# A change to a kernel

A Trainium2 kernel in raw Bass. Each change is traced through the code before it is run; then its result is given, and at the end why.

## The inputs

The reference program's inputs, by name, type and shape:

~~~text
x: float32 [8, 256, 256]
ctx_1024: float32 [8, 77, 256]
L0_attn_Wq: float32 [256, 16, 64]
L0_attn_Wkv_down: float32 [256, 64]
L0_attn_Wk_up: float32 [64, 16, 64]
L0_attn_Wv_up: float32 [64, 16, 64]
L0_attn_Wout: float32 [16, 64, 256]
L0_xattn_q_w: float32 [256, 256]
L0_xattn_q_b: float32 [256]
L0_xattn_kv_w: float32 [512, 256]
L0_xattn_kv_b: float32 [512]
L0_xattn_qn_w: float32 [16]
L0_xattn_qn_b: float32 [16]
L0_xattn_kn_w: float32 [16]
L0_xattn_kn_b: float32 [16]
L0_xattn_out_w: float32 [256, 256]
L0_xattn_out_b: float32 [256]
L0_ffn_gate_w: float32 [8, 256]
L0_ffn_w_gate: float32 [8, 1024, 256]
L0_ffn_w_up: float32 [8, 1024, 256]
L0_ffn_w_down: float32 [8, 256, 1024]
L1_attn_wq: float32 [256, 1024]
L1_attn_wk: float32 [256, 1024]
L1_attn_wv: float32 [256, 1024]
L1_attn_wo: float32 [1024, 256]
L1_attn_rel_emb: float32 [32, 16]
L1_xattn_Wq: float32 [256, 256]
L1_xattn_Wkv: float32 [512, 256]
L1_xattn_Wout: float32 [256, 256]
L1_xattn_bout: float32 [256]
L1_ffn_norm1_w: float32 [256]
L1_ffn_norm2_w: float32 [256]
L1_ffn_wq: float32 [256, 256]
L1_ffn_wk: float32 [256, 256]
L1_ffn_wv: float32 [256, 256]
L1_ffn_wo: float32 [256, 256]
L1_ffn_router_w: float32 [256, 8]
L1_ffn_sh_gate: float32 [256, 512]
L1_ffn_sh_up: float32 [256, 512]
L1_ffn_sh_down: float32 [512, 256]
L1_ffn_e_gate: float32 [8, 256, 512]
L1_ffn_e_up: float32 [8, 256, 512]
L1_ffn_e_down: float32 [8, 512, 256]
~~~

## The kernel

This version passes the check below. Parts that the changes do not touch are left out, as marked.

~~~python
from contextlib import ExitStack
import concourse.bass as bass
from concourse import mybir
F32 = mybir.dt.float32
F32R = mybir.dt.float32r
BF16 = mybir.dt.bfloat16
I32 = mybir.dt.int32
U32 = mybir.dt.uint32
ALU = mybir.AluOpType
ACT = mybir.ActivationFunctionType
AX_X = mybir.AxisListType.X
P = 128
B = 8
S = 256
D = 256
H = 16
TT = S // P
KD = D // P
NT = B * TT
# ... lines 20 to 22 left out
LN_EPS = 1e-5
# ... lines 24 to 26 left out
EULER = 2.718281828459045
def bcast(ap, axis, n):
    ap = ap.unsqueeze(axis)
    shape = list(ap.shape)
    shape[axis] = n
    return ap.broadcast_to(shape)
# ... lines 33 to 41 left out
class Chain:
    def __init__(self, eng, sem, before):
        self.eng, self.sem, self.before, self.n = eng, sem, before, 0
    def done(self, ins):
        ins.then_inc(self.sem, 1)
        self.n += 1
    def wait(self):
        self.eng.wait_ge(self.sem, self.before + self.n)
    def __call__(self, ins):
        self.done(ins)
        self.wait()
def make_constants(nc, ctx):
    ident = ctx.enter_context(nc.sbuf_tensor("ident", [P, P], F32))
# ... lines 55 to 58 left out
    sums = nc.dram_tensor("moe_sums", [B * S + P, D], F32).ap()
    zeroed = ctx.enter_context(nc.semaphore("const_zeroed"))
    made = ctx.enter_context(nc.semaphore("const_made"))
# ... lines 62 to 80 left out
    ident = consts[0]
# ... lines 82 to 94 left out
        def sb(n, shape, dt=F32):
            return ctx.enter_context(nc.sbuf_tensor(f"{name}_{n}", shape, dt))
        sem = Semaphores(nc, name)
        ctx.callback(sem.close)
        xb = sb("xb", [P, RX, TT, D])
        xT = sb("xT", [P, 2, KD, S], F32R)
        cb = sb("cb", [P, CT, D])
        cT = sb("cT", [P, 2, KD, KB + 2], F32R)
        raw = sb("raw", [P, KD, 3 * D])
# ... lines 104 to 109 left out
        top = sb("top", [P, 2, TT, P])
        pT = sb("pT", [P, 2, 4, S])
        ones = sb("ones", [P, 2, 2, HD])
# ... lines 113 to 119 left out
        stats = sb("stats", [P, TT, 6])
        mv = sb("mv", [P, TT, 2])
        rstd = sb("rstd", [P, TT])
# ... lines 123 to 155 left out
        w_centred, w_high, w_ready = sem("w_centred"), sem("w_high"), sem("w_ready")
        w_zeroed = sem("w_zeroed")
        zeroed, rows_set, halves, c_zeroed = sem("zeroed"), sem("rows_set"), sem("halves"), sem("c_zeroed")
# ... lines 159 to 164 left out
        ln_step, rs_asked, rs_done = sem("ln_step"), sem("rs_asked"), sem("rs_done")
# ... lines 166 to 172 left out
        block = ctx.enter_context(nc.Block())
# ... lines 174 to 217 left out
        def bank(what, b):
            return psF[:, NUMBER[what, b] % NF, :]
# ... lines 220 to 759 left out
                dve.tensor_tensor(q, bank(("top",), n)[:, 0:S], q, ALU.add).then_inc(q_shifted, 1)
# ... lines 761 to 885 left out
def narrow_stage(nc, name, kind, consts, x_in, x_out, w, extra_out=None):
    ident = consts[0]
# ... lines 888 to 900 left out
    with ExitStack() as ctx:
        def sb(n, shape, dt=F32):
            return ctx.enter_context(nc.sbuf_tensor(f"{name}_{n}", shape, dt))
        sem = Semaphores(nc, name)
        ctx.callback(sem.close)
        xb = sb("xb", [P, RX, TT, D])
        xT = sb("xT", [P, 2, KD, S], F32R)
        raw = sb("raw", [P, KD, 3 * D])
# ... lines 909 to 913 left out
        top = sb("top", [P, 2, TT, P])
        pT = sb("pT", [P, 2, 4, KT * S])
        ones = sb("ones", [P, 2, 2, HD])
# ... lines 917 to 921 left out
        stats = sb("stats", [P, TT, 6])
        mv = sb("mv", [P, TT, 2])
        rstd = sb("rstd", [P, TT])
# ... lines 925 to 961 left out
            xs = sb("xs", [P, TT, D])
# ... lines 963 to 965 left out
            base = sb("base", [P, TT, D])
        psS = ctx.enter_context(nc.psum_tensor(f"{name}_psS", [P, 2 if ctxed else 4, 512], F32))
# ... lines 968 to 970 left out
        w_in, w_scaled, w_high, w_ready = sem("w_in"), sem("w_scaled"), sem("w_high"), sem("w_ready")
        zeroed, rows_set, halves, c_zeroed = sem("zeroed"), sem("rows_set"), sem("halves"), sem("c_zeroed")
# ... lines 973 to 980 left out
        ln_step, rs_asked, rs_done = sem("ln_step"), sem("rs_asked"), sem("rs_done")
# ... lines 982 to 990 left out
        block = ctx.enter_context(nc.Block())
# ... lines 992 to 1023 left out
        def bank(what, b):
            return psF[:, NUMBER[what, b] % NF, :]
# ... lines 1026 to 1584 left out
                dve.tensor_tensor(q, bank(("top",), n)[:, 0:S], q, ALU.add).then_inc(q_shifted, 1)
# ... lines 1586 to 1688 left out
def wide_stage(nc, name, kind, consts, x_in, x_out, w):
    ident, ident_bf, mask_bf = consts[:3]
# ... lines 1691 to 1698 left out
    RX = 4
    RP = 3
    with ExitStack() as ctx:
        def sb(n, shape, dt=F32):
            return ctx.enter_context(nc.sbuf_tensor(f"{name}_{n}", shape, dt))
        sem = Semaphores(nc, name)
        ctx.callback(sem.close)
        xb = sb("xb", [P, RX, TT, D])
        xT = sb("xT", [P, 2, KD, S], F32R)
        probs = sb("probs", [P, RP, 2, PW])
        nmx = sb("nmx", [P, RP, 2, TT])
        sums = sb("sums", [P, RP, 2, TT])
# ... lines 1711 to 1716 left out
        stats = sb("stats", [P, TT, 6])
        mv = sb("mv", [P, TT, 2])
        rstd = sb("rstd", [P, TT])
# ... lines 1720 to 1730 left out
            wd = sb("wd", [P, 2, KD, P], F32R)
# ... lines 1732 to 1746 left out
            bias = sb("bias", [P, H, 3 * P])
# ... lines 1748 to 1757 left out
        psS = ctx.enter_context(nc.psum_tensor(f"{name}_psS", [P, 4, 512], F32))
# ... lines 1759 to 1773 left out
        ln_step, rs_asked, rs_done, halves = sem("ln_step"), sem("rs_asked"), sem("rs_done"), sem("halves")
        x_ready, x_stored = sem("x_ready"), sem("x_stored")
        block = ctx.enter_context(nc.Block())
# ... lines 1777 to 1989 left out
            def turn(g):
                pe.wait_ge(p_norm, g + 1)
                if g:
                    pe.wait_ge(t_taken, g)
                for j in range(2):
                    for k in range(BLOCKS):
                        at = k if latent else 2 * (k % 2) + k // 2
                        for r in range(2):
                            q = slice(64 * r, 64 * r + 64)
                            n = (j * BLOCKS + k) * 64
                            last = pe.transpose(psT[:, r, n:n + 64], probs[q, g % RP, j, at * P:(at + 1) * P], ident[q, q])
                last.then_inc(t_ready, 1)
# ... lines 2002 to 2120 left out
        def _(dve):
            if latent:
# ... lines 2123 to 2127 left out
                for quarter in range(4):
# ... lines 2129 to 2131 left out
                    ins = dve.tensor_tensor(dst[:, 1, :], psS[:, quarter, :], dst[:, 0, :], ALU.subtract)
# ... lines 2133 to 2137 left out
            else:
                for n, k in ((0, "q"), (1, "k")):
                    dve.wait_ge(pre_high, n + 1)
                    dve.tensor_tensor(wqkv[k][:, 1, :, :].rearrange("p a b -> p (a b)"), raw[k],
                                      wqkv[k][:, 0, :, :].rearrange("p a b -> p (a b)"), ALU.subtract).then_inc(lowered[n], 1)
            def set_bias():
                for h in range(H):
                    dve.wait_ge(pre_ready, h + 2)
                    dve.tensor_copy(bias[:, h, :], psT[:, h % 2, 0:3 * P]).then_inc(bias_made, 1)
            def row_max(g):
                r, slot = g % RP, 2 * (g % 2)
# ... lines 2149 to 2164 left out
            def inverse(g):
                r = g % RP
                dve.wait_ge(p_exp, g + 1)
                dve.reciprocal(rinv[:, r, :, :].rearrange("p h t -> p (h t)"),
                               sums[:, r, :, :].rearrange("p h t -> p (h t)")).then_inc(r_ready, 1)
# ... lines 2170 to 2175 left out
            def out_low(g):
                dve.wait_ge(o_high, g + 1)
                dve.tensor_tensor(oT[:, 1, g % NP, :], psO[:, 0:S], oT[:, 0, g % NP, :], ALU.subtract).then_inc(o_taken, 1)
            def take(what, b):
                if what[0] == "xT":
                    dve.wait_ge(item_high, HIGHS[what, b] + 1)
                    dve.tensor_tensor(xT[:, 1, :, :].rearrange("p c s -> p (c s)"), psF[:],
                                      xT[:, 0, :, :].rearrange("p c s -> p (c s)"), ALU.subtract).then_inc(item_taken, 1)
# ... lines 2184 to 2187 left out
            step = Chain(dve, ln_step, 0)
            def spread(b):
                dve.wait_ge(item_taken, taken(("out",), b))
                for t in range(TT):
                    step.done(dve.bn_stats(stats[:, t, :], y[:, t, :]))
                step.wait()
                for t in range(TT):
                    step.done(dve.bn_aggr(mv[:, t, :], stats[:, t, :]))
                step.wait()
                dve.tensor_scalar(rstd[:], mv[:, :, 1], LN_EPS, None, ALU.add).then_inc(rs_asked, 1)
            def finish(b):
# ... lines 2199 to 2201 left out
                for t in range(TT):
                    last = dve.tensor_scalar(xn[:, t, :], y[:, t, :], mv[:, t, 0:1], rstd[:, t:t + 1],
                                             ALU.subtract, ALU.mult)
# ... lines 2205 to 2218 left out
                if g >= 2:
                    out_low(g - 2)
                if (b, p, 0) in SLOTS:
                    take(*ORDER[SLOTS[b, p, 0]])
                copy_turned(g)
                if (b, p, 1) in SLOTS:
                    take(*ORDER[SLOTS[b, p, 1]])
                if b and p == 3:
                    spread(b - 1)
                if b and p == 5:
                    finish(b - 1)
            out_low(G - 2)
            out_low(G - 1)
# ... lines 2232 to 2285 stand in the diff
        sem = Semaphores(nc, "ec")
        ctx.callback(sem.close)
# ... lines 2288 to 2425 stand in the diff
                        for n, (c, a, b) in enumerate(products):
# ... lines 2427 to 2517 stand in the diff
                dve.tensor_tensor(flat, lg, bcast(rowx[:], 2, E), ALU.add).then_inc(shifted, 1)
                dve.wait_ge(exps, 1)
                ch(dve.tensor_reduce(rowx[:], flat, AX_X, ALU.add))
                ch(dve.reciprocal(rowx[:], rowx[:]))
                dve.tensor_tensor(flat, flat, bcast(rowx[:], 2, E), ALU.mult).then_inc(aff_ready, 1)
# ... lines 2523 to 2578 stand in the diff
    FC = F // P
    KT = K * NT
    NR = rows.shape[0] // P
    NG = NT + NR
    RX, RY = 4, 3
    GR = 4
    with ExitStack() as ctx:
        def sb(n, shape, dt=F32):
            return ctx.enter_context(nc.sbuf_tensor(f"moe_{n}", shape, dt))
        sem = Semaphores(nc, "moe")
        ctx.callback(sem.close)
        wts = sb("wts", [P, E + 1, 3, KD * F])
        router = sb("router", [P, KD, E])
        hx = sb("hx", [P, NT, ROW])
        xT = sb("xT", [P, NT, KD, P])
        acc = sb("acc", [P, NT, D])
        xg = sb("xg", [P, RX, ROW])
        gT = sb("gT", [P, 2, KD, P])
        h = sb("h", [P, 2, F])
        hT = sb("hT", [P, 2, FC, P])
# ... lines 2599 to 2601 left out
        iota = sb("iota", [P, E])
# ... lines 2603 to 2605 left out
        euler = sb("euler", [P, NT])
        halves = sb("halves", [P, NT])
# ... lines 2608 to 2610 left out
        hot = sb("hot", [P, K, NT, E])
        r1 = sb("r1", [P, NT])
        top = sb("top", [P, K, NT])
        first = sb("first", [P, NT])
        weight = sb("weight", [P, K, NT])
# ... lines 2616 to 2623 left out
        place_at = sb("place_at", [P, KT], U32)
# ... lines 2625 to 2627 left out
        stats = sb("stats", [P, NT, 6])
        mv = sb("mv", [P, NT, 2])
        rstd = sb("rstd", [P, NT])
        shift = sb("shift", [P, NT])
        psG = ctx.enter_context(nc.psum_tensor("moe_psG", [P, 2, 512], F32))
        psU = ctx.enter_context(nc.psum_tensor("moe_psU", [P, 2, 512], F32))
        psH = ctx.enter_context(nc.psum_tensor("moe_psH", [P, 512], F32))
        psX = ctx.enter_context(nc.psum_tensor("moe_psX", [P, 512], F32))
        psY = ctx.enter_context(nc.psum_tensor("moe_psY", [P, 512], F32))
        psR = ctx.enter_context(nc.psum_tensor("moe_psR", [P, 512], F32))
        router_loaded, shared_loaded, experts_loaded = sem("router_loaded"), sem("shared_loaded"), sem("experts_loaded")
        x_loaded = [sem(f"x_loaded{b}") for b in range(B)]
        base_loaded = sem("base_loaded")
        made, masked, ids_ready = sem("made"), sem("masked"), sem("ids_ready")
        tokens_turned, tokens_ready = sem("tokens_turned"), sem("tokens_ready")
        logits_ready, shifted, exps = sem("logits_ready"), sem("shifted"), sem("exps")
        route, hot_ready, ranks_ready = sem("route"), sem("hot_ready"), sem("ranks_ready")
# ... lines 2645 to 2649 left out
        gate_ready, up_ready, silu_ready, h_ready = sem("gate_ready"), sem("up_ready"), sem("silu_ready"), sem("h_ready")
        h_turned, hT_ready = sem("h_turned"), sem("hT_ready")
        y_ready, y_taken, y_added, base_stored = sem("y_ready"), sem("y_taken"), sem("y_added"), sem("base_stored")
        sums_loaded = [sem(f"sums_loaded{n}") for n in range(NT // GR)]
        ln_step, var_ready, rstd_ready, shift_ready = sem("ln_step"), sem("var_ready"), sem("rstd_ready"), sem("shift_ready")
        out_ready, stored = sem("out_ready"), sem("stored")
        def bank(b):
            return (psG, psU)[b % 2][:, b // 2 % 2, :]
        with nc.Block() as block:
            @block.sync
            def _(sp):
                def load(e, gate, up, down, done):
                    for j, src in enumerate((gate, up, down)):
                        n = KD if j < 2 else FC
                        sp.dma_start(wts[:, e, j, :].rearrange("p (c f) -> p c f", c=n), src).then_inc(done, 16)
# ... lines 2665 to 2759 left out
                def logits(b):
                    pe.wait_ge(tokens_ready, b + 1)
                    for t in range(b * TT, (b + 1) * TT):
                        for c in range(KD):
                            last = pe.matmul(psR[:, t * E:(t + 1) * E], xT[:, t, c, :], router[:, c, :],
                                             start=(c == 0), stop=(c == KD - 1))
                    return last
# ... lines 2767 to 2772 left out
                def turn_rows(j):
                    pe.wait_ge(xg_loaded[j % RX], 16 * (j // RX + 1))
                    if j:
                        pe.wait_ge(gT_ready, j)
                    for c in range(KD):
                        last = pe.transpose(psX[:, c * P:(c + 1) * P], xg[:, j % RX, c * P:(c + 1) * P], ident[:])
                    last.then_inc(xg_turned, 1)
                def up(g, e, x):
                    if g >= 2:
                        pe.wait_ge(h_ready, g - 1)
                    for j, ps, done in ((0, psG, gate_ready), (1, psU, up_ready)):
                        for c in range(KD):
                            last = pe.matmul(ps[:, g % 2, :], x[:, c, :], weights(e, j)[:, c * F:(c + 1) * F],
                                             start=(c == 0), stop=(c == KD - 1))
                        last.then_inc(done, 1)
# ... lines 2788 to 2798 left out
                def down(g, e):
                    pe.wait_ge(hT_ready, g + 1)
                    if g:
                        pe.wait_ge(y_taken, g)
                    for f in range(FC):
                        last = pe.matmul(psY[:, 0:D], hT[:, g % 2, f, :], weights(e, 2)[:, f * D:(f + 1) * D],
                                         start=(f == 0), stop=(f == FC - 1))
                    last.then_inc(y_ready, 1)
# ... lines 2807 to 2939 left out
                def product(g):
                    dve.wait_ge(silu_ready, g + 1)
                    dve.wait_ge(up_ready, g + 1)
                    dve.tensor_tensor(h[:, g % 2, :], h[:, g % 2, :], psU[:, g % 2, :], ALU.mult).then_inc(h_ready, 1)
# ... lines 2944 to 2976 left out
                def center(n):
                    at = slice(GR * n, GR * (n + 1))
                    dve.wait_ge(rstd_ready, n + 1)
                    dve.scalar_tensor_tensor(out=shift[:, at], in0=mv[:, at, 0], scalar=-1.0, in1=rstd[:, at],
                                             op0=ALU.mult, op1=ALU.mult).then_inc(shift_ready, 1)
# ... lines 2982 to 2995 left out
def attention_stage(nc, name, kind, consts, x_in, x_out, w, extra_out=None):
# ... lines 2997 to 3027 left out
        base = nc.dram_tensor("moe_base", [B * S, D], F32).ap()
# ... lines 3029 to 3069 left out
~~~

## The check

Each version is built for the chip and then run in the instruction-level simulator with its race detector on. The run must end, and the outputs must be finite and agree with the reference within bounds. A version can fail by a data race, a semaphore race, a deadlock, NaN or inf, wrong values, a read of memory that it has not written, or a refusal by the build. The simulator fills memory that was never written with NaN and refuses most reads of bytes that still belong to an earlier tile.

## Change 1, to the kernel above

~~~diff
--- before.py
+++ after.py
@@ -2232,54 +2232,17 @@
             take(("out",), B - 1)
             spread(B - 1)
             finish(B - 1)
-def layer_norm_tiles(nc, name, ctx, sem, acc, x_out):
-    F = 4
-    stats = ctx.enter_context(nc.sbuf_tensor(f"{name}_ln_stats", [P, NT, 6], F32))
-    mv = ctx.enter_context(nc.sbuf_tensor(f"{name}_ln_mv", [P, NT, 2], F32))
-    rstd = ctx.enter_context(nc.sbuf_tensor(f"{name}_ln_rstd", [P, NT], F32))
-    halves = ctx.enter_context(nc.sbuf_tensor(f"{name}_ln_halves", [P, NT], F32))
-    step_sem = sem("ln_step")
-    var_ready = sem("ln_var")
-    rstd_ready = sem("ln_rstd_ready")
-    halves_ready = sem("ln_halves_ready")
-    tile_ready = sem("ln_tile")
-    stored = sem("ln_stored")
-    with nc.Block() as block:
-        @block.vector
-        def _(dve):
-            step = Chain(dve, step_sem, 0)
-            for t in range(NT):
-                step.done(dve.bn_stats(stats[:, t, :], acc[:, t, :]))
-            step.wait()
-            for t in range(NT):
-                step.done(dve.bn_aggr(mv[:, t, :], stats[:, t, :]))
-            step.wait()
-            dve.tensor_scalar(rstd[:], mv[:, :, 1], LN_EPS, None, ALU.add).then_inc(var_ready, 1)
-            dve.wait_ge(rstd_ready, 1)
-            for t in range(NT):
-                dve.tensor_scalar(acc[:, t, :], acc[:, t, :], mv[:, t, 0:1], rstd[:, t:t + 1],
-                                  ALU.subtract, ALU.mult).then_inc(tile_ready, 1)
-        @block.gpsimd
-        def _(pool):
-            pool.memset(halves[:], -0.5).then_inc(halves_ready, 1)
-            pool.wait_ge(halves_ready, 1)
-            pool.wait_ge(var_ready, 1)
-            pool.tensor_tensor(rstd[:], rstd[:], halves[:], ALU.pow).then_inc(rstd_ready, 1)
-        @block.sync
-        def _(sp):
-            for n in range(NT // F):
-                sp.wait_ge(tile_ready, F * (n + 1))
-                b = F * n // TT
-                sp.dma_start(x_out[b:b + F // TT, :, :, :].rearrange("b p t d -> p b t d"),
-                             acc[:, F * n:F * (n + 1), :].rearrange("p (b t) d -> p b t d", t=TT)).then_inc(stored, 16)
-            sp.wait_ge(stored, 16 * (NT // F))
 def expert_choice_stage(nc, consts, x_in, x_out, a):
     ident = consts[0]
     E, I = 8, 1024
     K = S // E * 2
     SL = B * K
+    ST = SL // P
     IC = I // P
     BE = B * E
+    GR = NT // ST
+    sums = nc.dram_tensor("ec_sums", [B * S, D], F32).ap()
+    x_rows = x_in.rearrange("b p t d -> b t p d").rearrange("b t p d -> (b t p) d")
     with ExitStack() as ctx:
         def sb(n, shape, dt=F32):
             return ctx.enter_context(nc.sbuf_tensor(f"ec_{n}", shape, dt))
@@ -2288,138 +2251,153 @@
         xt = sb("x", [P, NT, D])
         acc = sb("acc", [P, NT, D])
         gate = sb("gate", [P, KD, E])
-        xT = sb("xT", [P, 2, KD, S])
+        xT = sb("xT", [P, 4, KD, S])
         aff = sb("aff", [P, TT, B, E])
         rowx = sb("rowx", [P, NT])
-        affT = sb("affT", [BE, S])
         work = sb("work", [BE, 2, S])
-        top8 = sb("top8", [BE, 2, 8])
-        ones = sb("ones", [BE, S])
-        slot = sb("slot", [BE, S])
-        slots = sb("slots", [P, TT, B, E])
-        iota = sb("iota", [P, K])
-        euler = sb("euler", [P, NT * E])
-        perm = sb("perm", [P, TT, B, K])
-        gperm = sb("gperm", [P, TT, B, K])
-        gT = sb("gT", [P, TT, B // 2, P])
+        top = sb("top", [BE, K])
+        top_at = sb("top_at", [BE, K], U32)
+        twice = sb("twice", [BE, 2, 2, K])
+        batch_at = sb("batch_at", [P, BE])
+        token = sb("token", [P, BE])
+        token_at = sb("token_at", [P, ST, E], U32)
+        share = sb("share", [P, ST, E])
+        halves = sb("halves", [P, NT])
+        xr = sb("xr", [P, 2, ST, D])
         wg = sb("wg", [P, 2, KD, I])
         wu = sb("wu", [P, 2, KD, I])
         wd = sb("wd", [P, 2, IC, D])
         wt = sb("wt", [P, 2, 2, KD, I], F32R)
-        xin = sb("xin", [P, KD, SL])
         xs = sb("xs", [P, 2, KD, SL], F32R)
         sg = sb("sg", [P, 2, SL])
         hT = sb("hT", [P, IC, SL])
-        yk = sb("yk", [P, SL // P, D])
+        yk = sb("yk", [P, 2, ST, D])
+        stats = sb("stats", [P, NT, 6])
+        mv = sb("mv", [P, NT, 2])
+        rstd = sb("rstd", [P, NT])
+        shift = sb("shift", [P, NT])
         psG = ctx.enter_context(nc.psum_tensor("ec_psG", [P, 2, 512], F32))
         psU = ctx.enter_context(nc.psum_tensor("ec_psU", [P, 2, 512], F32))
         psX = ctx.enter_context(nc.psum_tensor("ec_psX", [P, 2, 512], F32))
         psA = ctx.enter_context(nc.psum_tensor("ec_psA", [P, 2, 512], F32))
-        x_loaded, w_loaded = sem("x_loaded"), [sem("w0_loaded"), sem("w1_loaded")]
-        w_high, w_rest, x_high, x_rest = sem("w_high"), sem("w_rest"), sem("x_high"), sem("x_rest")
-        iota_ready = sem("iota_ready")
+        gate_loaded, x_loaded = sem("gate_loaded"), [sem(f"x_loaded{b}") for b in range(B)]
+        up_loaded, down_loaded = [sem("up_loaded0"), sem("up_loaded1")], [sem("down_loaded0"), sem("down_loaded1")]
+        sums_set = sem("sums_set")
         turned, turned_sb = sem("turned"), sem("turned_sb")
-        logits_ready, shifted, exps = sem("logits"), sem("shifted"), sem("exps")
-        aff_ready, affT_ready, slot_ready, slots_turned = (sem("aff_ready"), sem("affT_ready"), sem("slot_ready"),
-                                                           sem("slots_turned"))
-        route = sem("route")
-        perm_ready, gperm_ready = sem("perm_ready"), sem("gperm_ready")
-        misc_ready, misc_taken = sem("misc_ready"), sem("misc_taken")
+        logits_done, shifted, exps = sem("logits_done"), sem("shifted"), sem("exps")
+        aff_ready, affT_ready, made = sem("aff_ready"), sem("affT_ready"), sem("made")
+        route, twice_ready, twice_turned, tokens_ready, shares_ready = (
+            sem("route"), sem("twice_ready"), sem("twice_turned"), sem("tokens_ready"), sem("shares_ready"))
+        rows_loaded = [sem("rows_loaded0"), sem("rows_loaded1")]
+        x_turned, x_high, x_rest = sem("x_turned"), sem("x_high"), sem("x_rest")
+        w_high, w_rest = sem("w_high"), sem("w_rest")
         up_ready, silu_ready, h_ready = sem("up_ready"), sem("silu_ready"), sem("h_ready")
-        sum_ready, sum_taken = sem("sum_ready"), sem("sum_taken")
+        y_ready, y_taken, y_added = sem("y_ready"), sem("y_taken"), sem("y_added")
+        last_added = [sem(f"last_added{s}") for s in range(ST)]
+        sums_loaded = [sem(f"sums_loaded{s}") for s in range(ST)]
+        ln_step, var_ready, rstd_ready, shift_ready = sem("ln_step"), sem("var_ready"), sem("rstd_ready"), sem("shift_ready")
+        out_ready, stored = sem("out_ready"), sem("stored")
         wg_d = a["L0_ffn_w_gate"].rearrange("e (c p) i -> e p c i", p=P)
         wu_d = a["L0_ffn_w_up"].rearrange("e (c p) i -> e p c i", p=P)
         wd_d = a["L0_ffn_w_down"].rearrange("e (c p) d -> e p c d", p=P)
-        def over_experts(eng, prologue, step, epilogue):
-            prologue()
-            step(0, 0, False)
-            step(1, 1, False)
-            with eng.Fori(1, E // 2 - 1) as k:
-                step(k * 2, 0, False)
-                step(k * 2 + 1, 1, False)
-            step(E - 2, 0, False)
-            step(E - 1, 1, True)
-            epilogue()
+        def bank(b):
+            return (psX, psA)[b % 2][:, b // 2 % 2, :]
         with nc.Block() as block:
             @block.sync
             def _(sp):
-                sp.dma_start(gate[:], a["L0_ffn_gate_w"].rearrange("(c p) e -> p c e", p=P)).then_inc(x_loaded, 16)
+                def load_up(e):
+                    sp.dma_start(wg[:, e % 2, :, :], wg_d[e, :, :, :]).then_inc(up_loaded[e % 2], 16)
+                    sp.dma_start(wu[:, e % 2, :, :], wu_d[e, :, :, :]).then_inc(up_loaded[e % 2], 16)
+                def load_down(e):
+                    sp.dma_start(wd[:, e % 2, :, :], wd_d[e, :, :, :]).then_inc(down_loaded[e % 2], 16)
+                sp.dma_start(gate[:], a["L0_ffn_gate_w"].rearrange("(c p) e -> p c e", p=P)).then_inc(gate_loaded, 16)
                 for b in range(B):
-                    sp.dma_start(xt[:, b * TT:(b + 1) * TT, :], x_in[b, :, :, :]).then_inc(x_loaded, 16)
-                for b in range(B):
-                    sp.dma_start(acc[:, b * TT:(b + 1) * TT, :], x_in[b, :, :, :]).then_inc(x_loaded, 16)
-                def load(e, w):
-                    sp.dma_start(wg[:, w, :, :], wg_d[e, :, :, :]).then_inc(w_loaded[w], 16)
-                    sp.dma_start(wu[:, w, :, :], wu_d[e, :, :, :]).then_inc(w_loaded[w], 16)
-                    sp.dma_start(wd[:, w, :, :], wd_d[e, :, :, :]).then_inc(w_loaded[w], 16)
-                load(0, 0)
-                load(1, 1)
-                with sp.Fori(0, E // 2 - 1) as k:
-                    for w in range(2):
-                        sp.wait_ge(misc_ready, k * 12 + (6 * w + 8))
-                        load(k * 2 + (w + 2), w)
+                    sp.dma_start(xt[:, b * TT:(b + 1) * TT, :], x_in[b, :, :, :]).then_inc(x_loaded[b], 16)
+                load_up(0)
+                sp.dma_start(sums.rearrange("(p r) d -> p (r d)", p=P), x_rows.rearrange("(p r) d -> p (r d)", p=P))\
+                    .then_inc(sums_set, 16)
+                load_down(0)
+                load_up(1)
+                load_down(1)
+                for e in range(2, E):
+                    sp.wait_ge(w_rest, 2 * (e - 1))
+                    load_up(e)
+                    sp.wait_ge(y_ready, 2 * (e - 1))
+                    load_down(e)
+                for s in range(ST):
+                    sp.wait_ge(last_added[s], 16)
+                    sp.dma_start(acc[:, GR * s:GR * (s + 1), :],
+                                 sums[GR * s * P:GR * (s + 1) * P, :].rearrange("(t p) d -> p t d", p=P))\
+                        .then_inc(sums_loaded[s], 16)
+                for s in range(ST):
+                    sp.wait_ge(out_ready, GR * (s + 1))
+                    b = GR * s // TT
+                    sp.dma_start(x_out[b:b + GR // TT, :, :, :].rearrange("b p t d -> p b t d"),
+                                 acc[:, GR * s:GR * (s + 1), :].rearrange("p (b t) d -> p b t d", t=TT)).then_inc(stored, 16)
+                sp.wait_ge(stored, 16 * ST)
             @block.gpsimd
             def _(pool):
-                pool.iota(iota[:], pattern=[[1, K]], base=0, channel_multiplier=0,
-                          allow_small_or_imprecise_dtypes=True).then_inc(iota_ready, 1)
-                pool.memset(ones[:], 1.0).then_inc(iota_ready, 1)
-                pool.memset(euler[:], EULER).then_inc(iota_ready, 1)
-                pool.wait_ge(iota_ready, 3)
-                pool.wait_ge(shifted, 1)
-                flat = aff[:].rearrange("p t b e -> p (t b e)")
-                pool.tensor_tensor(flat, euler[:], flat, ALU.pow).then_inc(exps, 1)
-                def weight_rest(e, w):
-                    for j, raw in enumerate((wg, wu)):
-                        pool.wait_ge(w_high, e * 2 + (j + 1))
-                        pool.tensor_tensor(wt[:, 1, j, :, :], raw[:, w, :, :], wt[:, 0, j, :, :], ALU.subtract)\
-                            .then_inc(w_rest, 1)
-                def step(e, w, last):
-                    if not last:
-                        weight_rest(e + 1, 1 - w)
-                over_experts(pool, lambda: weight_rest(0, 0), step, lambda: None)
-            def logits(pe, b):
-                pe.wait_ge(turned_sb, b + 1)
-                for t in range(TT):
-                    at = (t * B + b) * E
-                    for c in range(KD):
-                        last = pe.matmul(psG[:, 0, at:at + E], xT[:, b % 2, c, t * P:(t + 1) * P], gate[:, c, :],
-                                         start=(c == 0), stop=(c == KD - 1))
-                return last
+                pool.iota(batch_at[:], pattern=[[S, B], [0, E]], base=0, channel_multiplier=0,
+                          allow_small_or_imprecise_dtypes=True).then_inc(made, 1)
+                pool.memset(halves[:], -0.5).then_inc(made, 1)
+                pool.wait_ge(made, 2)
+                def gather(e):
+                    if e >= 2:
+                        pool.wait_ge(x_turned, e - 1)
+                    for s in range(ST):
+                        pool.indirect_dma_start(xr[:, e % 2, s, :], None, x_rows,
+                                                bass.IndirectOffsetOnAxis(ap=token_at[:, s, e:e + 1], axis=0))\
+                            .then_inc(rows_loaded[e % 2], 16)
+                def add(e):
+                    if e:
+                        pool.wait_ge(y_added, 16 * ST * e)
+                    else:
+                        pool.wait_ge(sums_set, 16)
+                    for s in range(ST):
+                        pool.wait_ge(y_taken, e * ST + s + 1)
+                        pool.indirect_dma_start(sums, bass.IndirectOffsetOnAxis(ap=token_at[:, s, e:e + 1], axis=0),
+                                                yk[:, e % 2, s, :], None, compute_op=ALU.add)\
+                            .then_inc(y_added if e < E - 1 else last_added[s], 16)
+                pool.wait_ge(tokens_ready, 2)
+                gather(0)
+                gather(1)
+                for e in range(E):
+                    add(e)
+                    if e + 2 < E:
+                        gather(e + 2)
+                for s in range(ST):
+                    pool.wait_ge(var_ready, s + 1)
+                    at = slice(GR * s, GR * (s + 1))
+                    pool.tensor_tensor(rstd[:, at], rstd[:, at], halves[:, at], ALU.pow).then_inc(rstd_ready, 1)
             @block.tensor
             def _(pe):
-                pe.wait_ge(x_loaded, 16 * (2 * B + 1))
-                for b in range(B):
-                    if b >= 2:
-                        pe.wait_ge(turned_sb, b - 1)
+                def turn_batch(b):
+                    pe.wait_ge(x_loaded[b], 16)
+                    if b >= 4:
+                        pe.wait_ge(turned_sb, b - 3)
                     for c in range(KD):
                         for t in range(TT):
-                            last = pe.transpose(psX[:, b % 2, c * S + t * P:c * S + (t + 1) * P],
+                            last = pe.transpose(bank(b)[:, c * S + t * P:c * S + (t + 1) * P],
                                                 xt[:, b * TT + t, c * P:(c + 1) * P], ident[:])
                     last.then_inc(turned, 1)
-                    if b >= 1:
-                        logits(pe, b - 1)
-                logits(pe, B - 1).then_inc(logits_ready, 1)
-                pe.wait_ge(aff_ready, 1)
-                for t in range(TT):
-                    last = pe.transpose(psU[0:BE, 0, t * P:(t + 1) * P],
-                                        aff[:, t, :, :].rearrange("p b e -> p (b e)"), ident[:])
-                last.then_inc(affT_ready, 1)
-                pe.wait_ge(slot_ready, 1)
-                for t in range(TT):
-                    last = pe.transpose(psU[:, 0, t * BE:(t + 1) * BE], slot[:, t * P:(t + 1) * P], ident[:BE, :BE])
-                last.then_inc(slots_turned, 1)
-                def gather(e, m):
-                    pe.wait_ge(perm_ready, e + 1)
+                def logits(b):
+                    pe.wait_ge(turned_sb, b + 1)
+                    for t in range(TT):
+                        at = (t * B + b) * E
+                        for c in range(KD):
+                            last = pe.matmul(psG[:, 0, at:at + E], xT[:, b % 4, c, t * P:(t + 1) * P], gate[:, c, :],
+                                             start=(c == 0), stop=(c == KD - 1))
+                    last.then_inc(logits_done, 1)
+                def turn_rows(e):
+                    pe.wait_ge(rows_loaded[e % 2], 16 * ST * (e // 2 + 1))
+                    if e:
+                        pe.wait_ge(x_rest, KD * e)
                     for c in range(KD):
-                        if not (isinstance(m, int) and m == 0):
-                            pe.wait_ge(misc_taken, m + c - 1)
-                        for b in range(B):
-                            for t in range(TT):
-                                last = pe.matmul(psX[:, c, b * K:(b + 1) * K], xt[:, b * TT + t, c * P:(c + 1) * P],
-                                                 perm[:, t, b, :], start=(t == 0), stop=(t == TT - 1))
-                        last.then_inc(misc_ready, 1)
-                def up(e, w, i):
-                    if not (isinstance(e, int) and e == 0 and i < 2):
+                        for s in range(ST):
+                            last = pe.transpose(psX[:, c, s * P:(s + 1) * P], xr[:, e % 2, s, c * P:(c + 1) * P], ident[:])
+                    last.then_inc(x_turned, 1)
+                def up(e, i):
+                    if e or i >= 2:
                         pe.wait_ge(h_ready, e * IC + (i - 1))
                     for j, ps in enumerate((psG, psU)):
                         products = [(c, a, b) for c in range(KD) for a, b in ((0, 0), (0, 1), (1, 0))]
@@ -2427,91 +2405,97 @@
                             last = pe.matmul(ps[:, i % 2, :], wt[:, a, j, c, i * P:(i + 1) * P], xs[:, b, c, :],
                                              start=(n == 0), stop=(n == len(products) - 1))
                     last.then_inc(up_ready, 1)
-                def turn(e, m):
-                    pe.wait_ge(gperm_ready, e + 1)
-                    for t in range(TT):
-                        pe.wait_ge(misc_taken, m + t - 1)
-                        for b2 in range(B // 2):
-                            last = pe.transpose(psX[:, t, b2 * P:(b2 + 1) * P],
-                                                gperm[:, t, 2 * b2:2 * b2 + 2, :].rearrange("p b k -> p (b k)"),
-                                                ident[:])
-                        last.then_inc(misc_ready, 1)
-                def down(e, w, m):
-                    pe.wait_ge(h_ready, e * IC + IC)
+                def down(e):
+                    pe.wait_ge(h_ready, (e + 1) * IC)
+                    pe.wait_ge(down_loaded[e % 2], 16 * (e // 2 + 1))
                     for half in range(2):
-                        pe.wait_ge(misc_taken, m + half - 1)
-                        for s in range(2):
-                            st = 2 * half + s
+                        if e:
+                            pe.wait_ge(y_taken, (e - 1) * ST + 2 * half + 2)
+                        for s in (2 * half, 2 * half + 1):
                             for i in range(IC):
-                                last = pe.matmul(psX[:, half, s * D:(s + 1) * D], hT[:, i, st * P:(st + 1) * P],
-                                                 wd[:, w, i, :], start=(i == 0), stop=(i == IC - 1))
-                        last.then_inc(misc_ready, 1)
-                def scatter(e, m):
-                    pe.wait_ge(misc_taken, m)
-                    for b in range(B):
-                        if not (isinstance(e, int) and e == 0 and b < 2):
-                            pe.wait_ge(sum_taken, e * B + (b - 1))
-                        r = K * (b % 2)
-                        for t in range(TT):
-                            last = pe.matmul(psA[:, b % 2, t * D:(t + 1) * D], gT[r:r + K, t, b // 2, :],
-                                             yk[r:r + K, b // 2, :], start=True, stop=True)
-                        last.then_inc(sum_ready, 1)
-                def step(e, w, last):
-                    m = e * 6 + 2
-                    pe.wait_ge(w_loaded[w], e * 24 + (48 - 24 * w))
-                    pe.wait_ge(w_rest, e * 2 + 2)
-                    pe.wait_ge(x_rest, e + 1)
-                    up(e, w, 0)
-                    up(e, w, 1)
-                    if not (isinstance(e, int) and e == 0):
-                        scatter(e - 1, m)
-                    for i in range(2, IC):
-                        up(e, w, i)
-                    turn(e, m)
-                    if not last:
-                        gather(e + 1, m + 2)
-                    down(e, w, m + (2 if last else 4))
-                over_experts(pe, lambda: gather(0, 0), step, lambda: scatter(E - 1, 2 + 6 * E - 2))
+                                last = pe.matmul(psA[:, half, s % 2 * D:(s % 2 + 1) * D], hT[:, i, s * P:(s + 1) * P],
+                                                 wd[:, e % 2, i, :], start=(i == 0), stop=(i == IC - 1))
+                        last.then_inc(y_ready, 1)
+                turn_batch(0)
+                pe.wait_ge(gate_loaded, 16)
+                for b in range(1, B):
+                    turn_batch(b)
+                    logits(b - 1)
+                logits(B - 1)
+                pe.wait_ge(aff_ready, 1)
+                for t in range(TT):
+                    last = pe.transpose(psU[0:BE, 0, t * P:(t + 1) * P],
+                                        aff[:, t, :, :].rearrange("p b e -> p (b e)"), ident[:])
+                last.then_inc(affT_ready, 1)
+                for j in range(2):
+                    pe.wait_ge(twice_ready, j + 1)
+                    pe.transpose(psU[:, 1, j * BE:(j + 1) * BE], twice[:, j, :, :].rearrange("p d k -> p (d k)"),
+                                 ident[:BE, :BE]).then_inc(twice_turned, 1)
+                turn_rows(0)
+                for e in range(E):
+                    pe.wait_ge(w_rest, 2 * e + 2)
+                    pe.wait_ge(x_rest, KD * (e + 1))
+                    if e == 0:
+                        pe.wait_ge(shares_ready, 2)
+                    for i in range(IC):
+                        up(e, i)
+                    if e + 1 < E:
+                        turn_rows(e + 1)
+                    down(e)
             @block.scalar
             def _(act):
                 for b in range(B):
                     act.wait_ge(turned, b + 1)
-                    act.activation(xT[:, b % 2, :, :].rearrange("p c s -> p (c s)"), psX[:, b % 2, :], ACT.Copy)\
-                        .then_inc(turned_sb, 1)
-                def copy(dst, src, m):
-                    act.wait_ge(misc_ready, m + 1)
-                    act.activation(dst, src, ACT.Copy).then_inc(misc_taken, 1)
-                def gather(m):
+                    if b >= 4:
+                        act.wait_ge(logits_done, b - 3)
+                    act.activation(xT[:, b % 4, :, :].rearrange("p c s -> p (c s)"), bank(b), ACT.Copy).then_inc(turned_sb, 1)
+                act.wait_ge(shifted, 1)
+                flat = aff[:].rearrange("p t b e -> p (t b e)")
+                act.activation(flat, flat, ACT.Exp).then_inc(exps, 1)
+                def weight_high(e):
+                    act.wait_ge(up_loaded[e % 2], 32 * (e // 2 + 1))
+                    for j, raw in enumerate((wg, wu)):
+                        act.activation(wt[:, 0, j, :, :], raw[:, e % 2, :, :], ACT.Copy).then_inc(w_high, 1)
+                def row_high(e):
+                    act.wait_ge(x_turned, e + 1)
                     for c in range(KD):
-                        copy(xin[:, c, :], psX[:, c, :], m + c)
-                def weight_high(e, w, j):
-                    act.activation(wt[:, 0, j, :, :], (wg, wu)[j][:, w, :, :], ACT.Copy).then_inc(w_high, 1)
-                def first_expert():
-                    act.wait_ge(w_loaded[0], 48)
-                    weight_high(0, 0, 0)
-                    weight_high(0, 0, 1)
-                    gather(0)
-                def step(e, w, last):
-                    m = e * 6 + 2
+                        act.activation(xs[:, 0, c, :], psX[:, c, :], ACT.Copy).then_inc(x_high, 1)
+                weight_high(0)
+                row_high(0)
+                for e in range(E):
                     for i in range(IC):
-                        act.wait_ge(up_ready, e * IC + (i + 1))
+                        act.wait_ge(up_ready, e * IC + i + 1)
+                        if e or i >= 2:
+                            act.wait_ge(h_ready, e * IC + i - 1)
                         act.activation(sg[:, i % 2, :], psG[:, i % 2, :], ACT.Silu).then_inc(silu_ready, 1)
-                    for t in range(TT):
-                        copy(gT[:, t, :, :].rearrange("p b s -> p (b s)"), psX[:, t, :], m + t)
-                    if not last:
-                        act.wait_ge(w_loaded[1 - w], e * 24 + (48 + 24 * w))
-                        weight_high(e + 1, 1 - w, 0)
-                        gather(m + 2)
-                        weight_high(e + 1, 1 - w, 1)
-                    for half in range(2):
-                        copy(yk[:, 2 * half:2 * half + 2, :].rearrange("p s d -> p (s d)"), psX[:, half, :],
-                             m + (half + (2 if last else 4)))
-                over_experts(act, first_expert, step, lambda: None)
+                    if e + 1 < E:
+                        row_high(e + 1)
+                        weight_high(e + 1)
+                    if e >= 2:
+                        act.wait_ge(y_added, 16 * ST * (e - 1))
+                    for s in range(ST):
+                        act.wait_ge(y_ready, 2 * e + s // 2 + 1)
+                        act.activation(yk[:, e % 2, s, :], psA[:, s // 2, s % 2 * D:(s % 2 + 1) * D], ACT.Copy,
+                                       scale=share[:, s, e:e + 1]).then_inc(y_taken, 1)
+                for s in range(ST):
+                    act.wait_ge(shift_ready, s + 1)
+                    for t in range(GR * s, GR * (s + 1)):
+                        act.activation(acc[:, t, :], acc[:, t, :], ACT.Identity, bias=shift[:, t:t + 1],
+                                       scale=rstd[:, t:t + 1]).then_inc(out_ready, 1)
             @block.vector
             def _(dve):
                 ch = Chain(dve, route, 0)
-                dve.wait_ge(iota_ready, 3)
-                dve.wait_ge(logits_ready, 1)
+                def weight_rest(e):
+                    for j, raw in enumerate((wg, wu)):
+                        dve.wait_ge(w_high, 2 * e + j + 1)
+                        dve.tensor_tensor(wt[:, 1, j, :, :], raw[:, e % 2, :, :], wt[:, 0, j, :, :], ALU.subtract)\
+                            .then_inc(w_rest, 1)
+                def row_rest(e):
+                    for c in range(KD):
+                        dve.wait_ge(x_high, KD * e + c + 1)
+                        dve.tensor_tensor(xs[:, 1, c, :], psX[:, c, :], xs[:, 0, c, :], ALU.subtract).then_inc(x_rest, 1)
+                dve.wait_ge(made, 2)
+                dve.wait_ge(logits_done, B)
                 flat = aff[:].rearrange("p t b e -> p (t b) e")
                 lg = psG[:, 0, 0:NT * E].rearrange("p (r e) -> p r e", e=E)
                 ch(dve.tensor_reduce(rowx[:], lg, AX_X, ALU.max, negate=True))
@@ -2523,56 +2507,52 @@
                 dve.wait_ge(affT_ready, 1)
                 ch(dve.tensor_copy(work[:, 0, :], psU[0:BE, 0, 0:S]))
                 for r in range(K // 8):
-                    ch(dve.max(top8[:, r % 2, :], work[:, r % 2, :]))
-                    ch(dve.match_replace(work[:, 1 - r % 2, :], top8[:, r % 2, :], work[:, r % 2, :], -1.0))
-                chosen = work[:, 1, :]
-                ch(dve.tensor_scalar(chosen, work[:, 0, :], 0.0, None, ALU.is_lt))
-                ch(dve.tensor_tensor_scan(slot[:], ones[:], chosen, 0.0, ALU.mult, ALU.add))
-                ch(dve.tensor_tensor(slot[:], slot[:], chosen, ALU.mult))
-                dve.tensor_scalar(slot[:], slot[:], 1.0, None, ALU.subtract).then_inc(slot_ready, 1)
-                dve.wait_ge(slots_turned, 1)
-                ch(dve.tensor_copy(slots[:].rearrange("p t b e -> p (t b e)"), psU[:, 0, 0:TT * BE]))
-                def one_hot(e):
-                    dve.tensor_tensor(perm[:].rearrange("p t b k -> p (t b) k"), bcast(iota[:], 1, NT),
-                                      bcast(slots[:].rearrange("p t b e -> p (t b) e")[:, :, e], 2, K),
-                                      ALU.is_equal).then_inc(perm_ready, 1)
-                def split_tokens(e, m):
-                    dve.wait_ge(misc_taken, m)
-                    dve.tensor_copy(xs[:, 0, :, :], xin[:]).then_inc(x_high, 1)
-                    dve.wait_ge(x_high, e + 1)
-                    dve.tensor_tensor(xs[:, 1, :, :], xin[:], xs[:, 0, :, :], ALU.subtract).then_inc(x_rest, 1)
-                def first_expert():
-                    one_hot(0)
-                    split_tokens(0, KD)
-                def product(e, i):
-                    dve.wait_ge(silu_ready, e * IC + (i + 1))
-                    dve.tensor_tensor(hT[:, i, :], sg[:, i % 2, :], psU[:, i % 2, :], ALU.mult).then_inc(h_ready, 1)
-                def add(e):
-                    for b in range(B):
-                        dve.wait_ge(sum_ready, e * B + (b + 1))
-                        if not (isinstance(e, int) and e == 0):
-                            dve.wait_ge(sum_taken, e * B + (b + 1 - B))
-                        dst = acc[:, b * TT:(b + 1) * TT, :].rearrange("p t d -> p (t d)")
-                        dve.tensor_tensor(dst, dst, psA[:, b % 2, :], ALU.add).then_inc(sum_taken, 1)
-                def step(e, w, last):
-                    product(e, 0)
-                    product(e, 1)
-                    dve.wait_ge(perm_ready, e + 1)
-                    dve.tensor_tensor(gperm[:].rearrange("p t b k -> p (t b) k"),
-                                      perm[:].rearrange("p t b k -> p (t b) k"),
-                                      bcast(aff[:].rearrange("p t b e -> p (t b) e")[:, :, e], 2, K),
-                                      ALU.mult).then_inc(gperm_ready, 1)
-                    if not last:
-                        dve.wait_ge(gperm_ready, e + 1)
-                        one_hot(e + 1)
-                    if not (isinstance(e, int) and e == 0):
-                        add(e - 1)
-                    for i in range(2, IC):
-                        product(e, i)
-                    if not last:
-                        split_tokens(e + 1, e * 6 + (4 + KD))
-                over_experts(dve, first_expert, step, lambda: add(E - 1))
-        layer_norm_tiles(nc, "ec", ctx, sem, acc, x_out)
+                    best = top[:, 8 * r:8 * (r + 1)]
+                    ch(dve.max(best, work[:, r % 2, :]))
+                    ch.done(dve.max_index(top_at[:, 8 * r:8 * (r + 1)], best, work[:, r % 2, :]))
+                    ch(dve.match_replace(work[:, 1 - r % 2, :], best, work[:, r % 2, :], -1.0))
+                dve.tensor_copy(twice[:, 0, :, :], bcast(top_at[:], 1, 2)).then_inc(twice_ready, 1)
+                dve.tensor_copy(twice[:, 1, :, :], bcast(top[:], 1, 2)).then_inc(twice_ready, 1)
+                dve.wait_ge(twice_turned, 1)
+                ch(dve.tensor_tensor(token[:], psU[:, 1, 0:BE], batch_at[:], ALU.add))
+                for h in range(2):
+                    at = slice(h * K, (h + 1) * K)
+                    dve.tensor_copy(token_at[at, :, :], token[at, :].rearrange("p (s h e) -> p s h e", h=2, e=E)[:, :, h, :])\
+                        .then_inc(tokens_ready, 1)
+                dve.wait_ge(twice_turned, 2)
+                for h in range(2):
+                    at = slice(h * K, (h + 1) * K)
+                    dve.tensor_copy(share[at, :, :],
+                                    psU[at, 1, BE:2 * BE].rearrange("p (s h e) -> p s h e", h=2, e=E)[:, :, h, :])\
+                        .then_inc(shares_ready, 1)
+                weight_rest(0)
+                row_rest(0)
+                for e in range(E):
+                    for i in range(IC):
+                        dve.wait_ge(silu_ready, e * IC + i + 1)
+                        dve.tensor_tensor(hT[:, i, :], sg[:, i % 2, :], psU[:, i % 2, :], ALU.mult).then_inc(h_ready, 1)
+                    if e + 1 < E:
+                        row_rest(e + 1)
+                        weight_rest(e + 1)
+                def center(s):
+                    at = slice(GR * s, GR * (s + 1))
+                    dve.wait_ge(rstd_ready, s + 1)
+                    dve.scalar_tensor_tensor(out=shift[:, at], in0=mv[:, at, 0], scalar=-1.0, in1=rstd[:, at],
+                                             op0=ALU.mult, op1=ALU.mult).then_inc(shift_ready, 1)
+                step = Chain(dve, ln_step, 0)
+                for s in range(ST):
+                    at = slice(GR * s, GR * (s + 1))
+                    dve.wait_ge(sums_loaded[s], 16)
+                    for t in range(GR * s, GR * (s + 1)):
+                        step.done(dve.bn_stats(stats[:, t, :], acc[:, t, :]))
+                    step.wait()
+                    for t in range(GR * s, GR * (s + 1)):
+                        step.done(dve.bn_aggr(mv[:, t, :], stats[:, t, :]))
+                    step.wait()
+                    dve.tensor_scalar(rstd[:, at], mv[:, at, 1], LN_EPS, None, ALU.add).then_inc(var_ready, 1)
+                    if s:
+                        center(s - 1)
+                center(ST - 1)
 def moe_stage(nc, consts, x_in, base_in, x_out, a):
     ident, blank, rows, sums = consts[0], consts[3], consts[4], consts[5]
     E, F, K = 8, 512, 2
~~~

### Trace

1. Constants: E=8, K=64, SL=512, ST=4, IC=8, BE=64, GR=4, NT=16, KD=2. Hunks in order:
- H1 removes `layer_norm_tiles` and adds DRAM `ec_sums` [2048,256] and the view `x_rows`.
- H2 gives `xT` 4 slots and `yk` 2, adds `top`, `top_at`, `twice`, `token`, `token_at`, `share`, `xr` and the norm buffers, and adds semaphores. `bank(b)` spans psX and psA. SP loads, Pool gathers and scatter-adds, and PE `turn_batch`, `logits`, `turn_rows` are new.
- H3 moves `down` to psA, adds two `twice` transposes into `psU[:, 1]`, puts Exp and scaled copies on ACT, and moves `weight_rest` and `row_rest` to DVE.
- H4 adds `max_index`, the `token` and `share` copies, the product loop and an inline layer norm.

2. Space per partition in KiB: x 16, acc 16, xT 8, work 2, twice 1, xr 8, wg/wu/wd 48, wt 32, xs 8, sg 4, hT 16, yk 8, small buffers about 3. That is about 170 plus constants, well under 208. PSUM keeps four tensors of two banks.

3. Operands. Pool touches only SBUF and DRAM, and the indirect and accumulating DMAs are issued from Pool. `twice[:, j]` is [64,128], transposed with `ident[:64,:64]` into [128,64]. Each DVE op has at most one PSUM input. The definition of `x_in` is left out, so the `(b t p)` merge in `x_rows` cannot be checked.

4. Token turning. b=0..7 use psX0, psA0, psX1, psA1, then repeat. Can b=4 overwrite psX0 early? `pe.wait_ge(turned_sb, b - 3)` gives 1, the copy of b=0; b=7 waits for 4, the copy of b=3. `xT` slot 0 at b=4 has `act.wait_ge(logits_done, b - 3)`, and PE issues `logits(0)` right after `turn_batch(1)`, so no cycle forms. DVE reads psG0 only after `logits_done` reaches 8.

5. Top-k chain. `max_index` and `match_replace` both only read `best` and `work[:, r % 2]`. The `ch(...)` around `match_replace` waits for both before the next round. `top` and `top_at` are complete before the `twice` copies.

6. The `twice` transposes. DVE issues two copies back to back, each with `.then_inc(twice_ready, 1)`. PE at j=0 waits for 1, writes `psU[:, 1, 0:64]` and raises `twice_turned` to 1. At j=1 it waits only on `pe.wait_ge(twice_ready, j + 1)`, then writes `psU[:, 1, 64:128]`. DVE runs `dve.wait_ge(twice_turned, 1)` and then `dve.tensor_tensor(token[:], psU[:, 1, 0:BE], batch_at[:], ALU.add)`.
Is that read kept apart from the second transpose? Both lie in bytes 0..511 of bank `psU[:, 1]`, on all 128 partitions. The second transpose depends on a copy issued before the read, and nothing makes it wait on `route` or `tokens_ready`. The read waits for value 1; `dve.wait_ge(twice_turned, 2)` comes only after the `token_at` copies. Once the first transpose completes, the read and the second transpose are free together. The Trainium skill, "PSUM — Partial Sum Buffer", states that two engines on one bank and quadrant collide even on disjoint columns, and that guarding must go by bank, not by address. This is an unordered TensorE write against a VectorE read of one bank.

7. Indices. Partition p of the transpose holds rank p % 64, and column b·8+e holds batch b, expert e. `batch_at` adds 256·b and is covered by `dve.wait_ge(made, 2)`. `token_at[p, s, e]` takes column (2s+h)·8+e with h = p // 64. Slot s therefore names rows 512s..512s+511, unique within one DMA barring tied affinities. SP's load s reads rows `GR*s*P` = 512s onward after `last_added[s]`, the same range. `share` uses the identical mapping.

8. Gathers. `gather(2)` waits for `x_turned` 1, so `xr` slot 0 has been turned; `gather(7)` waits for 6, expert 5. `rows_loaded[e % 2]` is awaited at 64, 128, 192, 256, and the next four DMAs on that semaphore start only after the turn that passed the wait. Only one set of increments can meet each value.

9. Scatter-adds. The Trainium skill, "DMA: Bandwidth & Descriptors", warns that an accumulating DMA loses writes landing beside it. `add(0)` waits for `sums_set` 16, `add(3)` for `y_added` 192, `add(7)` for 448, so experts never overlap. The four DMAs of one expert hit disjoint batches by step 7. ACT refills `yk` slot e % 2 after `y_added` 64(e−1): 64 at e=2, 384 at e=7. Those totals precede the next expert's issue and are exact.

10. Weights. `load_up(2)` waits for `w_rest` 2, after both readers of slot 0; `load_up(7)` waits for 12, expert 5. `load_down(e)` waits for `y_ready` 2(e−1), the end of `down(e-2)`. `weight_high(e+1)` rewrites `wt[:, 0]` after ACT passed `up_ready` 8e+8, and PE passed `w_rest` 2e+2 before those matmuls. `weight_rest` follows through `w_high`.

11. Rows. `turn_rows(e)` waits for `x_rest` 2e, which itself follows `x_high`. ACT and DVE take psX bank c one after the other. `row_high(e+1)` rewrites `xs[:, 0]` after `x_turned` e+2, raised by a transpose issued after `up(e, 7)`. The Trainium skill, "TensorE: Matmul & The Clock Gate", states that matmuls finish in program order, which covers the readers of `xs` and, through `up_ready`, the readers of `hT`.

12. psA, psU and `sg`. ACT reads bank s // 2 after `y_ready` 2e+1 or 2e+2, each raised after the whole bank is written. PE reuses a bank after `y_taken` 4(e−1)+2·half+2: 2 and 4 at e=1, 26 and 28 at e=7. `up(0, 1)` writes psU1 after `shares_ready` 2, a wait that also orders `share` before ACT's use. `sg` reuse has `act.wait_ge(h_ready, e * IC + i - 1)`.

13. Progress. `turn_rows(e+1)` needs `gather(e+1)`, which follows `add(e-1)` and ACT's copies of expert e−1. `weight_high(e+1)` needs `load_up(e+1)`, behind `y_ready` of expert e−2. Every arrow points to earlier experts. In the norm, `var_ready`, `rstd_ready`, `shift_ready` and `out_ready` reach 4, 4, 4 and 16, matching their waits, and `halves` is set under `made`.

14. Weighing. The one open fault is step 6, and it is unordered on every schedule. It is met during routing, before any gather or expert work. Smaller risks are the unseen `x_in` layout and how the detector bounds indirect writes to `sums`; the second would also show as a data race. The forecast is a data race on bank `psU[:, 1]`, and a pass is expected only if disjoint columns of one bank go unreported.

Verdict before the run: it fails with a data race (chance of passing: 22 in 100).

### Result

The version failed with a data race.

~~~text
PsumBankConflict: PSUM bank conflict (core 0): DVE READ(ec_psU) and the earlier PE WRITE(ec_psU) both use PSUM bank 3, partitions 0-31, and nothing orders them: the earlier instruction is PE instruction #3563 and engine DVE is only synchronized with PE instructions through #3562.
Prior Instruction I-8294 :  PE Matmult wait:S[ec_twice_ready]>=2 out=[dt.float32@ec_psU_set+576:[[1024, 128], [1, 64]]] in=[dt.float32@ident_set:[[128, 64], [1, 64]], dt.float32@ec_twice_set+128:[[256, 64], [1, 128]]] start_tensor_calc=True stop_tensor_calc=True is_transpose=True tile_size=(64, 128) tile_position=(0, 0)  update:S[ec_twice_turned]++1
Current Instruction I-9918 : DVE TensorTensor wait:S[ec_twice_turned]>=1 out=[dt.float32@ec_token_set:[[64, 128], [1, 64]]] in=[dt.float32@ec_psU_set+512:[[1024, 128], [1, 64]], dt.float32@ec_batch_at_set:[[64, 128], [1, 64]]] op=AluOpType.add  update:S[ec_route]++1
~~~

## Trying a fix

Step 6 found this fault: PE #3563 is the second `twice` transpose (`ec_psU+576`, `ec_twice_ready>=2`), and DVE's `token` add at `ec_psU+512` is synchronized only through #3562. The first bank 3 read must wait until `twice_turned` reaches 2.

~~~diff
--- before.py
+++ after.py
@@ -2514,5 +2514,5 @@
                 dve.tensor_copy(twice[:, 0, :, :], bcast(top_at[:], 1, 2)).then_inc(twice_ready, 1)
                 dve.tensor_copy(twice[:, 1, :, :], bcast(top[:], 1, 2)).then_inc(twice_ready, 1)
-                dve.wait_ge(twice_turned, 1)
+                dve.wait_ge(twice_turned, 2)
                 ch(dve.tensor_tensor(token[:], psU[:, 1, 0:BE], batch_at[:], ALU.add))
                 for h in range(2):
~~~

Count 2 comes from the second transpose, so both writes precede every DVE read of bank 3. Both `twice_ready` increments are issued before this wait, so no cycle forms, and `up(0, 1)` still waits for `shares_ready` 2. The later wait for 2 becomes redundant. No space is added. The remaining risk is a fault that routing hid: a race reported among the indirect accesses to `sums`, or wrong values. A pass is more likely than not. Chance of passing: 77 in 100.

The patched version gave wrong values.

~~~text
output 0 (8, 256, 256): relative error 3.457e-02 (under 2e-2 is asked for); farthest at (0, 79, 88): 0.06756015866994858 for -2.2427351474761963
~~~

### A second try, on top of the first

The bank conflict is gone, and an error that it hid now shows: 3.457e-02 in relative error, farthest at (0, 79, 88). The index mapping, the waits and the scatter ranges recount correctly, and a mapping slip would likely disturb far more. An error this small fits a few wrongly routed tokens. Change 1 replaced Pool's `euler[:]` power by `act.activation(flat, flat, ACT.Exp)`. The Trainium skill, "ScalarE: Activation LUTs", gives `exp` errors up to 165 ULP. `dve.max` and `match_replace` rank these affinities, so near the cut after 64 tokens an approximate value likely swaps one token for another, a discrete change. The repair must supply the former power before ranking, with `euler` set under `made`. Nothing later restores the ranking.

~~~diff
--- before.py
+++ after.py
@@ -2264,4 +2264,5 @@
         share = sb("share", [P, ST, E])
         halves = sb("halves", [P, NT])
+        euler = sb("euler", [P, NT * E])
         xr = sb("xr", [P, 2, ST, D])
         wg = sb("wg", [P, 2, KD, I])
@@ -2341,5 +2342,9 @@
                           allow_small_or_imprecise_dtypes=True).then_inc(made, 1)
                 pool.memset(halves[:], -0.5).then_inc(made, 1)
-                pool.wait_ge(made, 2)
+                pool.memset(euler[:], EULER).then_inc(made, 1)
+                pool.wait_ge(made, 3)
+                pool.wait_ge(shifted, 1)
+                flat = aff[:].rearrange("p t b e -> p (t b e)")
+                pool.tensor_tensor(flat, euler[:], flat, ALU.pow).then_inc(exps, 1)
                 def gather(e):
                     if e >= 2:
@@ -2450,7 +2455,4 @@
                         act.wait_ge(logits_done, b - 3)
                     act.activation(xT[:, b % 4, :, :].rearrange("p c s -> p (c s)"), bank(b), ACT.Copy).then_inc(turned_sb, 1)
-                act.wait_ge(shifted, 1)
-                flat = aff[:].rearrange("p t b e -> p (t b e)")
-                act.activation(flat, flat, ACT.Exp).then_inc(exps, 1)
                 def weight_high(e):
                     act.wait_ge(up_loaded[e % 2], 32 * (e // 2 + 1))
@@ -2495,5 +2497,5 @@
                         dve.wait_ge(x_high, KD * e + c + 1)
                         dve.tensor_tensor(xs[:, 1, c, :], psX[:, c, :], xs[:, 0, c, :], ALU.subtract).then_inc(x_rest, 1)
-                dve.wait_ge(made, 2)
+                dve.wait_ge(made, 3)
                 dve.wait_ge(logits_done, B)
                 flat = aff[:].rearrange("p t b e -> p (t b) e")
~~~

Pool computes the affinities as in the passing version, so the ranking should again agree with the reference. `shifted` comes from DVE before it waits for `exps`, and Pool's gathers wait for later routing anyway, so no cycle forms. `made` now ends at 3 in both waits, and `euler` takes 512 bytes per partition. The doubt is the diagnosis: a later routing flip would give a similar error. Chance of passing: 66 in 100.

The patched version passed the check.

The run confirms both repairs: the bank conflict is gone, and wrong values vanish once the power replaces `ACT.Exp`; the patched version was not run on a chip. The patch cures both faults but gives up Exp on ACT and the overlap of the `token` work with the second transpose. "must wait until `twice_turned` reaches 2" is too strong: moving that transpose to `psU[:, 0]` would also separate them. No run counted swapped tokens, and "165 ULP" was measured for inputs in [1,2), whereas shifted logits are at most 0.

## Why change 1 failed

Two rules decide the case. The Trainium skill, "PSUM — Partial Sum Buffer", states that two engines on one bank and quadrant collide even on disjoint columns, so guarding goes by bank. Before the change, both `slot` transposes were covered by one increment of `slots_turned`, raised by the last of them, so DVE's read followed both.

The second rule concerns values. A ranking is discrete: a small difference in an affinity near the cut can exchange one chosen token for another, and the whole expert contribution moves with it. Before the change Pool's `euler` power supplied the ranked values. With all else in the first patched version unchanged, restoring it brought the outputs within bounds, so the wrong values came from replacing the power with `ACT.Exp`. That tokens were exchanged near the cut is inferred: the runs do not show whether any token moved or how large the simulator's Exp error is.

By the same skill page, a chip would be harmed whenever the two PSUM accesses overlap: it raises `PSUM_COLLISION`, and the read can return wrong values, here token indices (not run).

The trace in hindsight. Step 6 decided the first failure: it named the two accesses, the bank and the wait value that was too low. Step 14's "The one open fault is step 6" is wrong. Step 1 noted that the change "puts Exp and scaled copies on ACT", but no step weighed what another exponential does to the ranking in step 5, and that fault showed once the conflict was gone. Two details of step 1 are also wrong. `weight_rest` moves to DVE from Pool, but `row_rest` is new, and the subtraction it replaces, in `split_tokens`, already ran on DVE. PE's `logits` is called new, but the removed lines already define `logits(pe, b)`.

Step 14's doubt about disjoint columns is settled: they are reported. Its two side risks are settled for this check as well. The patched version keeps the `x_rows` view of step 3 and the indirect adds into `sums`, and it built, ran without a reported race and passed.

To carry over. When another engine reads one of several TensorE results packed into one PSUM bank, check that every TensorE write to that bank in the quadrants being read is ordered before or after the read, not only the write of the columns being read. When a change replaces the function that computes ranked values, check its accuracy as well as its ordering, because a small error near the cut can change which tokens are chosen.
